# Attention pass: the Vector engine folds the Pool partial sums, and the per-head output sum runs one group earlier

A Trainium2 kernel in raw Bass, reviewed for correctness before it was run.

## The reference

~~~python
import numpy as np
import jax
import jax.numpy as jnp
def _softmax(x, axis=-1):
    return jax.nn.softmax(x, axis=axis)
def _gelu(x):
    return jax.nn.gelu(x, approximate=True)
def _silu(x):
    return jax.nn.silu(x)
def _sigmoid(x):
    return jax.nn.sigmoid(x)
def _layernorm(x, axis=-1, eps=1e-05):
    m = jnp.mean(x, axis=axis, keepdims=True)
    v = jnp.var(x, axis=axis, keepdims=True)
    return (x - m) / jnp.sqrt(v + eps)
def _scatter_add(tgt, idx, src, axis=0):
    return tgt.at[idx].add(src)
def _segment_sum(src, seg, n):
    return jax.ops.segment_sum(src, seg, n)
kernel_name = 'mk_perceiver_d1_seqx_r2_0ef1a9'
def setup_inputs(seed: int=0):
    np.random.seed(seed)
    _w = jnp.asarray
    def _rec_inputs():
        import jax
        import jax.numpy as jnp
        _rk = jax.random.key(seed)
        x = -0.0002928 + 1 * jax.random.normal(jax.random.fold_in(_rk, 1), (1, 512, 512), jnp.float32)
        _lenS = 512 - jax.random.randint(jax.random.fold_in(_rk, 7), (1,), 0, max(1, 512 // 4) + 1, jnp.int32)
        _lenS2 = 8192 - jax.random.randint(jax.random.fold_in(_rk, 8), (1,), 0, max(1, 8192 // 4) + 1, jnp.int32)
        _ctx_1024P = jax.random.normal(jax.random.fold_in(_rk, 11), (1, 16, 512), jnp.float32)
        _ctx_1024c = jax.random.dirichlet(jax.random.fold_in(_rk, 511), 0.3 * jnp.ones((16,), jnp.float32), (1, 8192))
        _ctx_1024t = jnp.einsum('bsk,bkd->bsd', _ctx_1024c, _ctx_1024P)
        _ctx_1024t = _ctx_1024t * jax.lax.rsqrt(jnp.mean(jnp.square(_ctx_1024t)) + 1e-12) * 0.953939
        ctx_1024 = -1.39393e-06 + 0.999914 * (_ctx_1024t + 0.3 * jax.random.normal(jax.random.fold_in(_rk, 611), (1, 8192, 512), jnp.float32))
        return (x, ctx_1024)
    x, ctx_1024 = _rec_inputs()
    def _L0_xattn_setup():
        import jax, jax.numpy as jnp
        import numpy as np
        D_MODEL = 512
        N_HEADS = 16
        key = jax.random.key(seed)
        ks = jax.random.split(key, 11)
        B, L, S, D = (2, 1024, 1024, D_MODEL)
        s = 1.0 / np.sqrt(D)
        return {'Q': jax.random.normal(ks[0], (B, L, D), jnp.float32), 'K': jax.random.normal(ks[1], (B, S, D), jnp.float32), 'V': jax.random.normal(ks[2], (B, S, D), jnp.float32), 'Wq': jax.random.normal(ks[3], (D, D), jnp.float32) * s, 'bq': jnp.zeros((D,), jnp.float32), 'Wk': jax.random.normal(ks[4], (D, D), jnp.float32) * s, 'bk': jnp.zeros((D,), jnp.float32), 'Wv': jax.random.normal(ks[5], (D, D), jnp.float32) * s, 'bv': jnp.zeros((D,), jnp.float32), 'We': jax.random.normal(ks[6], (D, D), jnp.float32) * s, 'be': jnp.zeros((D,), jnp.float32)}
    _L0_xattn_all = _L0_xattn_setup()
    _L0_xattn_in = {k: v for k, v in _L0_xattn_all.items() if k in ('Wq', 'bq', 'Wk', 'bk', 'Wv', 'bv', 'We', 'be')}
    del _L0_xattn_all
    def _L0_attn_setup():
        import jax, jax.numpy as jnp
        import numpy as np
        EPS = 1e-12
        key = jax.random.key(seed)
        k1, k2 = jax.random.split(key)
        b, n, d = (4, 2048, 512)
        x = jax.random.normal(k1, (b, n, d), dtype=jnp.float32)
        W_qkva = jax.random.normal(k2, (3 * d, d), dtype=jnp.float32) * 0.02
        gamma = jnp.ones((d,), dtype=jnp.float32)
        return {'x': x, 'W_qkva': W_qkva, 'gamma': gamma}
    _L0_attn_all = _L0_attn_setup()
    _L0_attn_in = {k: v for k, v in _L0_attn_all.items() if k in ('W_qkva', 'gamma')}
    del _L0_attn_all
    def _L0_ffn_setup():
        import jax, jax.numpy as jnp
        import numpy as np
        TOP_K = 4
        key = jax.random.key(seed)
        ks = jax.random.split(key, 6)
        B, S, H, I, E = (2, 512, 512, 512, 16)
        SD = I * 1
        s = 0.02
        return {'hidden_states': jax.random.normal(ks[0], (B, S, H), jnp.float32), 'gate_w': jax.random.normal(ks[1], (E, H), jnp.float32) * s, 'w1': jax.random.normal(ks[2], (E, I, H), jnp.float32) * s, 'w2': jax.random.normal(ks[3], (E, H, I), jnp.float32) * s, 'shared_gu': jax.random.normal(ks[4], (2 * SD, H), jnp.float32) * s, 'shared_down': jax.random.normal(ks[5], (H, SD), jnp.float32) * s}
    _L0_ffn_all = _L0_ffn_setup()
    _L0_ffn_in = {k: v for k, v in _L0_ffn_all.items() if k in ('gate_w', 'w1', 'w2', 'shared_gu', 'shared_down')}
    del _L0_ffn_all
    return {'x': x, 'ctx_1024': ctx_1024, 'L0_xattn_Wq': _L0_xattn_in['Wq'], 'L0_xattn_bq': _L0_xattn_in['bq'], 'L0_xattn_Wk': _L0_xattn_in['Wk'], 'L0_xattn_bk': _L0_xattn_in['bk'], 'L0_xattn_Wv': _L0_xattn_in['Wv'], 'L0_xattn_bv': _L0_xattn_in['bv'], 'L0_xattn_We': _L0_xattn_in['We'], 'L0_xattn_be': _L0_xattn_in['be'], 'L0_attn_W_qkva': _L0_attn_in['W_qkva'], 'L0_attn_gamma': _L0_attn_in['gamma'], 'L0_ffn_gate_w': _L0_ffn_in['gate_w'], 'L0_ffn_w1': _L0_ffn_in['w1'], 'L0_ffn_w2': _L0_ffn_in['w2'], 'L0_ffn_shared_gu': _L0_ffn_in['shared_gu'], 'L0_ffn_shared_down': _L0_ffn_in['shared_down']}
def reference(x, ctx_1024, L0_xattn_Wq, L0_xattn_bq, L0_xattn_Wk, L0_xattn_bk, L0_xattn_Wv, L0_xattn_bv, L0_xattn_We, L0_xattn_be, L0_attn_W_qkva, L0_attn_gamma, L0_ffn_gate_w, L0_ffn_w1, L0_ffn_w2, L0_ffn_shared_gu, L0_ffn_shared_down):
    import jax
    import jax.numpy as jnp
    def _L0_xattn_ref(Q, K, V, Wq, bq, Wk, bk, Wv, bv, We, be):
        import jax, jax.numpy as jnp
        import numpy as np
        D_MODEL = 512
        N_HEADS = 16
        B, L, D = Q.shape
        S = K.shape[1]
        H = N_HEADS
        E = D // H
        q = (Q @ Wq + bq).reshape(B, L, H, E)
        k = (K @ Wk + bk).reshape(B, S, H, E)
        v = (V @ Wv + bv).reshape(B, S, H, E)
        scale = 1.0 / np.sqrt(E)
        scores = jnp.einsum('blhe,bshe->bhls', q, k)
        A = jax.nn.softmax(scale * scores, axis=-1)
        out = jnp.einsum('bhls,bshd->blhd', A, v).reshape(B, L, H * E)
        return out @ We + be
    def _L0_attn_ref(x, W_qkva, gamma):
        import jax, jax.numpy as jnp
        import numpy as np
        EPS = 1e-12
        d = gamma.shape[0]
        scale = d ** 0.5
        norm = jnp.maximum(jnp.linalg.norm(x, axis=-1, keepdims=True), EPS)
        xn = x / norm * scale * gamma
        h = jnp.einsum('bnd,ed->bne', xn, W_qkva)
        q, kv, a = jnp.split(h, 3, axis=-1)
        a = jax.nn.sigmoid(a)
        def binop(e_i, e_j):
            a_i, kv_i = e_i
            a_j, kv_j = e_j
            return (a_j * a_i, a_j * kv_i + kv_j)
        _, y = jax.lax.associative_scan(binop, (a, kv), axis=1)
        return q * y
    def _L0_ffn_ref(hidden_states, gate_w, w1, w2, shared_gu, shared_down):
        import jax, jax.numpy as jnp
        import numpy as np
        TOP_K = 4
        orig_shape = hidden_states.shape
        H = orig_shape[-1]
        x = hidden_states.reshape(-1, H)
        T = x.shape[0]
        E = gate_w.shape[0]
        logits = x @ gate_w.T
        probs = jax.nn.softmax(logits, axis=-1)
        topv, topi = jax.lax.top_k(probs, TOP_K)
        topv = topv / jnp.sum(topv, axis=-1, keepdims=True)
        W = jnp.zeros((T, E), x.dtype).at[jnp.arange(T)[:, None], topi].set(topv)
        h = jax.nn.silu(jnp.einsum('th,eih->tei', x, w1))
        routed = jnp.einsum('tei,ehi,te->th', h, w2, W)
        gu = x @ shared_gu.T
        gate, up = jnp.split(gu, 2, axis=-1)
        shared = jax.nn.silu(gate) * up @ shared_down.T
        return (routed + shared).reshape(orig_shape)
    x = x + _L0_xattn_ref(_layernorm(x, axis=-1), ctx_1024, ctx_1024, L0_xattn_Wq, L0_xattn_bq, L0_xattn_Wk, L0_xattn_bk, L0_xattn_Wv, L0_xattn_bv, L0_xattn_We, L0_xattn_be)
    x = x + _L0_attn_ref(_layernorm(x, axis=-1), L0_attn_W_qkva, L0_attn_gamma)
    x = x + _L0_ffn_ref(_layernorm(x, axis=-1), L0_ffn_gate_w, L0_ffn_w1, L0_ffn_w2, L0_ffn_shared_gu, L0_ffn_shared_down)
    return x
_drawn_inputs = setup_inputs
def setup_inputs(seed=0):
    import zlib
    import numpy as np
    out = dict(_drawn_inputs(seed))
    spreads = {'L0_xattn_bq': (0.0, 0.362),
     'L0_xattn_bk': (0.0, 0.8),
     'L0_xattn_bv': (0.0, 0.1),
     'L0_xattn_be': (0.0, 0.1),
     'L0_attn_gamma': (1.0, 0.2)}
    factors = {}
    for name, (base, spread) in spreads.items():
        noise = np.random.default_rng([zlib.crc32(name.encode()), seed]).standard_normal(out[name].shape)
        drawn = base * np.exp(spread * noise) if base else spread * noise
        out[name] = jnp.asarray(drawn.astype(out[name].dtype))
    for name, factor in factors.items():
        out[name] = (out[name] * factor).astype(out[name].dtype)
    return out
~~~

## The kernel before

This version passed the check below.

Parts that the change does not touch are left out, as marked.

~~~python
from contextlib import ExitStack
import concourse.bass as bass
from concourse import mybir
F32 = mybir.dt.float32
F32R = mybir.dt.float32r
ALU = mybir.AluOpType
ACT = mybir.ActivationFunctionType
AX = mybir.AxisListType
P = 128
D = 512
KT = D // P
T = 512
TT = T // P
S = 8192
H = 16
E = D // H
HT = P // E
CH = 512
NCH = S // CH
KEYT = S // P
NG = KEYT // 4
QUARTERS = 4
QK = S // QUARTERS
NEXP = 16
TOPK = 4
LN_EPS = 1e-5
NORM_EPS = 1e-12
SCALE = float(E) ** -0.5
PASS1_GROUPS = 14
PASS1 = [("max", k // TT, k % TT) for k in range(NCH * TT)]
RING = (5, 6, 7)
ITEMS = len(PASS1) + 2
LATE_CHUNKS = (0, 1, NCH - 2, NCH - 1)
EARLY = (NCH - len(LATE_CHUNKS)) * TT
LATE = [(EARLY + n, ("max", LATE_CHUNKS[n // TT], n % TT)) for n in range(TT * len(LATE_CHUNKS))]
SUM = 4 * len(PASS1) // PASS1_GROUPS
SROWS = 3 * E + 2
PAIRS = KEYT // 2
SLOTS = 6
POOL_PAIRS = KEYT // 3
POOL_ADDS = POOL_PAIRS - 1
def slot_of(u, p):
    return (p + SLOTS // 2 * u) % SLOTS
def slot_before(u, p):
    for back in range(1, 2 * SLOTS):
        q = p - back
        if q >= 0 and slot_of(u, q) == slot_of(u, p) or q < 0 and slot_of(1 - u, q + PAIRS) == slot_of(u, p):
            return back, q % PAIRS
def pool_adds(p):
    return max([1] + [t // 3 for t in (2 * p, 2 * p + 1) if t % 3])
def number(n):
    return n + 1 if n >= SUM else n
def schedule(first, last):
    out = []
    n = len(PASS1)
    for g in range(NG):
        mine = [] if last else [("item", number(k)) + PASS1[k] for k in
                                range(min(n, g * n // PASS1_GROUPS), min(n, (g + 1) * n // PASS1_GROUPS))]
        cuts = [mine[0:1], mine[1:2], mine[2:3], mine[3:]]
        if g == 3 and not first:
            cuts[3] = cuts[3] + [("item", SUM, "sum", 0, 0)]
        if g == NG - 1 and not last:
            cuts[1] = cuts[1] + [("item", ITEMS - 1, "neg", 0, 0)]
        pv = [("pv", (g - 1) % NG, b) for b in range(2)] if g > 0 or not first else []
        out += [("st", g, 0)] + cuts[0] + [("st", g, 1)] + cuts[1] + cuts[2] + pv + cuts[3]
    return out
def ring_at(h, k):
    banks, bank = len(RING), k % len(RING)
    if isinstance(h, int) and h == H - 1:
        k = bank
    left_out = [number(n) for n in range(EARLY)] + [SUM, ITEMS + SUM]
    if isinstance(h, int) and h < 1:
        left_out = [n for n in left_out if n < (h + 1) * ITEMS + k]
    return ((h + 1) * ITEMS + k - len(left_out),
            (h + 1) * (ITEMS // banks) + k // banks - len([n for n in left_out if n % banks == bank]), bank)
def wait(eng, sem, value):
    if isinstance(value, int) and value <= 0:
        return
    eng.wait_ge(sem, value)
def perceiver_program(nc, x, ctxT, wq, bq, wk, bk, wv, bv, we, be, w_qkvaT, gamma, gate_wT, w1T, w2T,
                      sguT, sdownT, out):
    def rows(ap):
        return ap.rearrange("(k p) n -> p k n", p=P)
    kh_d = nc.dram_tensor("kh_scratch", (D, S), F32, kind="Internal").ap()
    kl_d = nc.dram_tensor("kl_scratch", (D, S), F32, kind="Internal").ap()
    qh_d = nc.dram_tensor("qh_scratch", (D, T), F32, kind="Internal").ap()
    ql_d = nc.dram_tensor("ql_scratch", (D, T), F32, kind="Internal").ap()
    v_d = nc.dram_tensor("v_scratch", (H, P, KEYT * E), F32, kind="Internal").ap()
    att_d = nc.dram_tensor("att_scratch", (D, T), F32, kind="Internal").ap()
    den_d = nc.dram_tensor("den_scratch", (D, T), F32, kind="Internal").ap()
    with ExitStack() as whole:
        def alloc(ctx):
            return (lambda name, shape, dt=F32: ctx.enter_context(nc.sbuf_tensor(name, shape, dt)))
        def sem(name):
            return whole.enter_context(nc.semaphore(name))
        sb = alloc(whole)
        psum = whole.enter_context(nc.psum_tensor("psum", [P, 8, 512], F32))
        X = sb("X", [P, TT, D])
        XN = sb("XN", [P, TT, D])
        AH = sb("AH", [P, KT, T], F32R)
        AL = sb("AL", [P, KT, T], F32R)
# ... lines 102 to 130 left out
        def inverse_root_dve(eng):
# ... lines 132 to 136 left out
            link(eng, eng.scalar_tensor_tensor(out=t0[:, :], in0=sd[:, :], scalar=0.5, in1=t0[:, :],
                                               op0=ALU.mult, op1=ALU.add))
            link(eng, eng.reciprocal(rs[:, :], t0[:, :]))
        adds = [0]
        def row_moments_dve(eng, add=None):
            for t in range(TT):
                if add is not None:
                    adds[0] += 1
                    add(t).then_inc(dve_added, 1)
                    eng.wait_ge(dve_added, adds[0])
                ins = eng.bn_stats(stats[:, t, :], X[:, t, :])
# ... lines 148 to 150 left out
            link(eng, ins)
        def layer_norm_dve(eng, add=None):
            row_moments_dve(eng, add)
            eng.tensor_scalar(ve[:, :], mv[:, :, 1], LN_EPS, None, ALU.add).then_inc(dve_ve, 1)
            inverse_root_dve(eng)
            for t in range(TT):
# ... lines 157 to 173 left out
        def product3(eng, bank_ap, lh, ll, rh, rl, m=None, ready=None):
            n = 0
            for k in range(KT):
                if ready is not None:
                    eng.wait_ge(ready[0], ready[2] + k + 1)
                    eng.wait_ge(ready[1], ready[2] + k + 1)
# ... lines 180 to 183 left out
        with ExitStack() as ctx:
# ... lines 185 to 197 left out
            FIRST = 7
            VBANK = (4, 5, 6, 4)
            WQ, WK, WV = range(3)
            ORDER = (WK, WV, WQ)
# ... lines 202 to 227 left out
            def _(eng):
# ... lines 229 to 241 left out
                def load_chunks(i, keys):
                    for u in range(2):
# ... lines 244 to 246 left out
                        if keys:
                            eng.wait_ge(s_kvst, 48 * (i * 2 + u - 1))
                            for part, src in enumerate((kh_d, kh_d, kl_d)):
                                eng.dma_start(kfirst[part * E:(part + 1) * E, u, :].bitcast(F32),
                                              src[0:E, bass.ds((i * 2 + u - 2) * CH, CH)]).then_inc(s_kf[u], 16)
                load_chunks(1, keys=False)
                with eng.Fori(2, NCH // 2) as i:
                    load_chunks(i, keys=True)
            @block.gpsimd
            def _(eng):
# ... lines 257 to 273 left out
            def _(eng):
# ... lines 275 to 277 left out
                def split(i, u):
# ... lines 279 to 281 left out
                    eng.activation(chi[:, u, :, :], craw[:, u, :, :], ACT.Copy).then_inc(act_ch, 1)
                def chunk(i, u, last=False, queries=False):
                    c = i * 2 + u
                    if not last:
                        split(i + u, 1 - u)
                    wait(eng, s_kvst, 48 * c)
# ... lines 288 to 310 left out
                high_w(WQ)
                chunk(0, 1, queries=True)
                for m in range(KT):
                    eng.wait_ge(pe_q, KT)
# ... lines 315 to 326 left out
                chunk(NCH // 2 - 1, 0)
                chunk(NCH // 2 - 1, 1, last=True)
                eng.wait_ge(s_kvst, 48 * NCH)
            @block.tensor
            def _(eng):
                def keys(c, u):
                    for m in range(KT):
                        wait(eng, dve_kl, 4 * (c - 1) + m + 1)
                        product3(eng, psum[:, m, :], wh[:, WK, :, :], wl[:, WK, :, :], chi[:, u, :, :], clo[:, u, :, :],
                                 slice(m * P, (m + 1) * P)).then_inc(pe_k, 1)
                def values(i, u, first=True):
                    c = i * 2 + u
                    for t in range(4):
                        if first:
# ... lines 341 to 343 left out
                            eng.matmul(psum[:, FIRST, :], qfirst[:, t * P:(t + 1) * P], kfirst[:, u, :],
                                       start=True, stop=True).then_inc(first_ready, 1)
                        wait(eng, dve_v, 4 * c + 1 if t == 3 else 4 * (c - 1) + (t + 1 if t else 4))
                        product3(eng, psum[:, VBANK[t], :], chi[:, u, :, :], clo[:, u, :, :], wh[:, WV, :, :],
                                 wl[:, WV, :, :], slice(t * P, (t + 1) * P)).then_inc(pe_v, 1)
                def chunk(i, u, first=True):
                    c = i * 2 + u
                    eng.wait_ge(act_ch, c + 1)
# ... lines 352 to 360 left out
                eng.wait_ge(pool_wl, 2)
                values(0, 0, first=False)
                eng.wait_ge(act_ch, 2)
                eng.wait_ge(dve_cl, 2)
# ... lines 365 to 368 left out
                transpose_pe(eng, 0)
                values(0, 1, first=False)
                eng.wait_ge(act_hi, KT)
                eng.wait_ge(dve_lo, KT)
# ... lines 373 to 377 left out
                eng.wait_ge(dve_q, KT)
                chunk(1, 0, first=False)
                chunk(1, 1, first=False)
                eng.wait_ge(s_qf, 48)
                chunk(2, 0)
# ... lines 383 to 387 left out
            def _(eng):
                def split(c, u):
                    eng.wait_ge(act_ch, c + 1)
                    eng.tensor_tensor(clo[:, u, :, :], craw[:, u, :, :], chi[:, u, :, :].bitcast(F32), ALU.subtract)\
                       .then_inc(dve_cl, 1)
                def chunk(i, u, last=False, queries=False, first=True):
                    c = i * 2 + u
                    if not last:
                        split(c + 1, 1 - u)
                    for m in range(KT):
                        eng.wait_ge(act_kh, 4 * c + m + 1)
                        eng.scalar_tensor_tensor(out=klo[:, m, :], in0=psum[:, m, :], scalar=bcol[:, 1, m:m + 1],
                                                 in1=khi[:, m, :].bitcast(F32), op0=ALU.add, op1=ALU.subtract)\
                           .then_inc(dve_kl, 1)
                    if queries:
# ... lines 403 to 407 left out
                    for t in range(4):
# ... lines 409 to 413 left out
                        eng.tensor_tensor(vsb[:, :, t, :], psum[:, VBANK[t], :].rearrange("p (h e) -> p h e", e=E),
                                          brow[:, 0, :].rearrange("p (h e) -> p h e", e=E), ALU.add)\
                           .then_inc(dve_v, 1)
                split(0, 0)
                eng.wait_ge(s_kv_bias, 16 * 2)
                chunk(0, 0, first=False)
                eng.wait_ge(s_x, 16)
                layer_norm_dve(eng)
                chunk(0, 1, queries=True, first=False)
                eng.wait_ge(s_small, 16 * 3)
                for m in range(KT):
                    eng.wait_ge(pe_q, m + 1)
                    eng.tensor_scalar(q32[:, m, :], psum[:, m, :], bcol[:, 0, m:m + 1], SCALE,
                                      ALU.add, ALU.mult).then_inc(dve_q, 1)
                for m in range(KT):
                    eng.wait_ge(act_qh, m + 1)
                    eng.tensor_tensor(AL[:, m, :], q32[:, m, :], AH[:, m, :].bitcast(F32), ALU.subtract)\
                       .then_inc(dve_ql, 1)
                chunk(1, 0, first=False)
                chunk(1, 1, first=False)
                with eng.Fori(2, NCH // 2 - 1) as i:
                    chunk(i, 0)
                    chunk(i, 1)
                chunk(NCH // 2 - 1, 0)
                chunk(NCH // 2 - 1, 1, last=True)
        with ExitStack() as ctx:
            sb2 = alloc(ctx)
            ks = [sb2(f"ks{n}", [P, S], F32R) for n in range(2)]
            qmax = [sb2(f"qmax{n}", [P, T], F32R) for n in range(2)]
            qexp = [sb2(f"qexp{n}", [P, T], F32R) for n in range(2)]
            vh = [sb2(f"vh{n}", [P, KEYT, E]) for n in range(2)]
            prob = sb2("prob", [P, 2 * SLOTS, T])
            pool_sum = [sb2(f"pool_sum{n}", [P, 2, T]) for n in range(2)]
            ones = sb2("ones", [P, E])
            sel = sb2("sel", [P, 2 * E])
            m4 = sb2("m4", [P, TT])
            nm = sb2("nm", [P, TT, E], F32R)
            xd = sb2("xd", [P, KT, T])
            osb = sb2("osb", [P, T])
            att = [sb2(f"att{n}", [2 * E, T]) for n in range(2)]
            const_c = sem("const_c")
            s_kq = [[sem(f"s_k{n}q{q}") for q in range(QUARTERS)] for n in range(2)]
            s_q1 = [sem(f"s_q1_{n}") for n in range(2)]
            s_q2 = [sem(f"s_q2_{n}") for n in range(2)]
            s_vh = [sem(f"s_vh{n}") for n in range(2)]
            st_ready = sem("st_ready")
            exp_done = sem("exp_done")
            pv_done = sem("pv_done")
            pool_added = sem("pool_added")
            ring_ready = sem("ring_ready")
            ring_free = [sem(f"ring_free{n}") for n in range(len(RING))]
            nm_zero = sem("nm_zero")
            nm_ready = sem("nm_ready")
            max_step = sem("max_step")
            sums_out = sem("sums_out")
            last_sums = sem("last_sums")
            s_xt = sem("s_xt")
            inverted = sem("inverted")
            s_attst = [sem(f"s_attst{n}") for n in range(2)]
            def taken(eng, at):
                eng.wait_ge(ring_free[at[2]], at[1] + 1)
            OUT = 4
            block = ctx.enter_context(nc.Block())
            def head_rows(ap, h):
                return ap[bass.ds(h * E, E), :]
            @block.sync
            def _(eng):
                def load_quarter(h, n, q):
                    cols = slice(q * QK, (q + 1) * QK)
                    for part, src in enumerate((kh_d, kh_d, kl_d)):
                        eng.dma_start(ks[n][part * E:(part + 1) * E, cols].bitcast(F32), head_rows(src, h)[:, cols])\
                           .then_inc(s_kq[n][q], 16)
                def load_q(h, tile, s):
                    for part, src in enumerate((qh_d, ql_d, qh_d)):
                        eng.dma_start(tile[part * E:(part + 1) * E, :].bitcast(F32), head_rows(src, h))\
                           .then_inc(s, 16)
                def load_v(h, n):
                    eng.dma_start(vh[n][:, :, :].rearrange("p t e -> p (t e)"), v_d[h, :, :]).then_inc(s_vh[n], 16)
                load_q(0, qmax[0], s_q1[0])
                load_quarter(0, 0, 0)
                load_quarter(0, 0, QUARTERS - 1)
                load_q(0, qexp[0], s_q2[0])
                load_q(1, qmax[1], s_q1[1])
                load_quarter(1, 1, 0)
# ... lines 498 to 502 left out
                def store(h, u):
                    taken(eng, ring_at(h + 1, SUM))
                    eng.dma_start(head_rows(att_d, h), att[u][0:E, :]).then_inc(s_attst[u], 16)
                    eng.dma_start(head_rows(den_d, h), att[u][E:2 * E, :]).then_inc(s_attst[u], 16)
                def load_outputs(xt, xd, heads, part):
                    for n in range(2):
                        eng.wait_ge(s_attst[n], 16 + 32 * len(range(n, heads, 2)))
                    eng.dma_start(xt, part(att_d)).then_inc(s_xt, 16)
                    eng.dma_start(xd, part(den_d)).then_inc(s_xt, 16)
                def step(i, u, first=False, has_next=True, has_next2=True):
                    h = i * 2 + u
                    if has_next2:
                        eng.wait_ge(nm_ready, h + 1)
                        load_q(h + 2, qmax[u], s_q1[u])
                    if has_next:
                        wait(eng, pv_done, PAIRS * h)
                        load_q(h + 1, qexp[1 - u], s_q2[1 - u])
                        load_v(h + 1, 1 - u)
                    if not has_next:
                        load_outputs(XN[:, 0:KT - 1, :], xd[:, 0:KT - 1, :], (KT - 1) * HT, lambda ap: rows(ap)[:, 0:KT - 1, :])
                    if not first:
                        store(h - 1, 1 - u)
                    if not has_next:
                        done = (HT - 1) * E
                        load_outputs(XN[0:done, KT - 1, :], xd[0:done, KT - 1, :], H - 1, lambda ap: ap[D - P:D - P + done, :])
                    if has_next2:
                        for q in range(QUARTERS):
                            eng.wait_ge(st_ready, PAIRS * h + PAIRS // QUARTERS * (q + 1))
                            load_quarter(h + 2, u, q)
                step(0, 0, first=True)
                step(0, 1)
                with eng.Fori(1, H // 2 - 1) as i:
                    step(i, 0)
                    step(i, 1)
                step(H // 2 - 1, 0, has_next2=False)
                step(H // 2 - 1, 1, has_next=False, has_next2=False)
            @block.gpsimd
            def _(eng):
                eng.memset(ones[:, :], 1.0).then_inc(const_c, 1)
                eng.memset(sel[:, :], 0.0).then_inc(const_c, 1)
                for j in range(4):
# ... lines 544 to 550 left out
                eng.wait_ge(const_c, 8)
                def step(h, u, use_over=True):
                    for k in range(1, POOL_PAIRS):
                        if k == 1 and use_over:
                            taken(eng, ring_at(h - 1, SUM))
                        eng.wait_ge(exp_done, h * PAIRS + (3 * k + 2) // 2 + 1)
                        tiles = [(3 * n + 1 + SLOTS * u) % (2 * SLOTS) for n in (0, k)]
# ... lines 558 to 560 left out
                        else:
                            so_far = pool_sum[u][:, :, :]
                            eng.wait_ge(pool_added, h * POOL_ADDS + k - 1)
                        eng.tensor_tensor(pool_sum[u][:, :, :], so_far, pair, ALU.add).then_inc(pool_added, 1)
                step(0, 0, use_over=False)
                step(1, 1, use_over=False)
                with eng.Fori(1, H // 2) as i:
                    step(i * 2, 0)
                    step(i * 2 + 1, 1)
            @block.scalar
            def _(eng):
                def copy_out(h):
                    eng.wait_ge(pv_done, PAIRS * (h + 1))
                    eng.activation(osb[:, :], psum[:, OUT, :], ACT.Copy).then_inc(sums_out, 1)
                def step(h, u, first=False):
                    for p in range(PAIRS):
                        eng.wait_ge(st_ready, h * PAIRS + p + 1)
                        back, q = slot_before(u, p)
                        wait(eng, pv_done, h * PAIRS + p - back + 1)
                        if not (first and back > p):
                            eng.wait_ge(pool_added, (h * POOL_ADDS - (POOL_ADDS if back > p else 0)) + pool_adds(q))
                        at, b = 2 * slot_of(u, p), p % 2
                        eng.activation(prob[:, at:at + 2, :], psum[:, 2 * b:2 * b + 2, :], ACT.Exp).then_inc(exp_done, 1)
                        if p == 1 and not first:
                            copy_out(h - 1)
                step(0, 0, first=True)
                step(1, 1)
                with eng.Fori(1, H // 2) as i:
                    step(i * 2, 0)
                    step(i * 2 + 1, 1)
                copy_out(H - 1)
            @block.tensor
            def _(eng):
                def item(e, at, n, use=None, h=None):
                    _, _, kind, kc, qt = e
                    quarter, rest = divmod(kc, NCH // QUARTERS)
                    if kind == "max" and qt == 0 and rest == 0:
                        if quarter == 0:
                            eng.wait_ge(s_q1[n], 48 * use + 48)
                        eng.wait_ge(s_kq[n][quarter], 48 * use + 48)
                    if kind == "neg":
                        eng.wait_ge(nm_ready, h + 2)
                    if kind == "sum":
                        eng.wait_ge(sums_out, h)
                        eng.wait_ge(pool_added, h * POOL_ADDS)
                    bank = RING[at[2]]
                    wait(eng, ring_free[at[2]], at[1])
                    if kind == "neg":
                        for t in range(TT):
                            ins = eng.matmul(psum[3 * E:P, bank, t * P:(t + 1) * P], nm[:, t, :].bitcast(F32),
                                             ident[:, :], start=True, stop=True, tile_position=(0, 3 * E))
                    elif kind == "sum":
                        for j in range(2):
                            eng.matmul(psum[j * E:(j + 1) * E, bank, :], sel[:, j * E:(j + 1) * E], osb[:, :],
                                       start=True, stop=(j == 0), tile_position=(0, j * E))
                        for t in range(2):
                            ins = eng.matmul(psum[E:2 * E, bank, :], ones[:, :], pool_sum[n][:, t, :],
                                             start=False, stop=(t == 1), tile_position=(0, E))
                    else:
                        ins = eng.matmul(psum[:, bank, :], qmax[n][0:3 * E, qt * P:(qt + 1) * P],
                                         ks[n][0:3 * E, kc * CH:(kc + 1) * CH], start=True, stop=True)
                    ins.then_inc(ring_ready, 1)
                def summed(h, u, g, b):
                    p = 2 * g + b
                    eng.wait_ge(exp_done, h * PAIRS + p + 1)
                    for n in (2 * p, 2 * p + 1):
                        tile = prob[:, 2 * slot_of(u, p) + n % 2, :]
                        shares = [(n % 3, vh[u][:, n, :], n < 3, n >= KEYT - 3)]
                        if n % 3 == 0:
                            shares.append((3, ones[:, :], n == 0, n == KEYT - 1))
                        for j, left, start, stop in shares:
                            ins = eng.matmul(psum[j * E:(j + 1) * E, OUT, :], left, tile, start=start, stop=stop,
                                             tile_position=(0, j * E))
                    ins.then_inc(pv_done, 1)
                def step(i, u, first=False, last=False):
                    h = i * 2 + u
                    eng.wait_ge(s_q2[u], 48 * i + 48)
                    eng.wait_ge(s_vh[u], 16 * i + 16)
                    taken(eng, ring_at(-1 if first else h - 1, ITEMS - 1))
                    for e in schedule(first, last):
                        if e[0] == "st":
                            _, g, b = e
                            wait(eng, exp_done, h * PAIRS + 2 * g + b - 1)
                            for t in range(2):
                                key = (4 * g + 2 * b + t) * P
                                if first and key % QK == 0:
                                    eng.wait_ge(s_kq[0][key // QK], 48)
                                ins = eng.matmul(psum[:, 2 * b + t, :], ks[u][0:SROWS, key:key + P], qexp[u][0:SROWS, :],
                                                 start=True, stop=True)
                            ins.then_inc(st_ready, 1)
                        elif e[0] == "pv":
# ... lines 652 to 654 left out
                            else:
                                if g == 0 and b == 0:
                                    wait(eng, sums_out, h)
                                summed(h, u, g, b)
                        else:
                            item(e, ring_at(h, e[1]), 1 - u, i + u, h)
                for k, it in LATE:
                    if it[1:] == (NCH - 2, 0):
                        eng.wait_ge(s_kq[0][QUARTERS - 1], 48)
                    item(("item", number(k)) + it, ring_at(-1, number(k)), 0, 0, -1)
                item(("item", ITEMS - 1, "neg", 0, 0), ring_at(-1, ITEMS - 1), 0, h=-1)
                eng.wait_ge(const_c, 8)
                step(0, 0, first=True)
                step(0, 1)
                with eng.Fori(1, H // 2 - 1) as i:
                    step(i, 0)
                    step(i, 1)
                step(H // 2 - 1, 0)
                step(H // 2 - 1, 1, last=True)
                summed(H - 1, 1, NG - 1, 0)
                summed(H - 1, 1, NG - 1, 1)
                eng.wait_ge(sums_out, H)
                eng.wait_ge(pool_added, H * POOL_ADDS)
                for j in range(2):
                    eng.matmul(psum[P - E:P, j, :], sel[:, j * E:(j + 1) * E], osb[:, :], start=True, stop=(j == 0),
                               tile_position=(0, P - E))
                for t in range(2):
                    ins = eng.matmul(psum[P - E:P, 1, :], ones[:, :], pool_sum[1][:, t, :], start=False, stop=(t == 1),
                                     tile_position=(0, P - E))
                ins.then_inc(last_sums, 1)
            @block.vector
            def _(eng):
                eng.memset(nm[:, :, :].bitcast(F32), 0.0).then_inc(nm_zero, 1)
                for n in range(2):
                    eng.memset(att[n][:, :], 0.0).then_inc(s_attst[n], 16)
                def take(e, at, n, stores=None):
                    _, _, kind, kc, qt = e
                    src = psum[:, RING[at[2]], :]
                    eng.wait_ge(ring_ready, at[0] + 1)
                    if kind == "max":
                        ins = eng.tensor_reduce(mx[:, qt, kc:kc + 1], src, AX.X, ALU.max)
                    elif kind == "neg":
                        ins = eng.tensor_copy(qexp[n][3 * E:SROWS, :], psum[3 * E:SROWS, RING[at[2]], :])
                    else:
                        eng.wait_ge(s_attst[n], 32 * stores + 16)
                        ins = eng.tensor_copy(att[n][:, :], src[0:2 * E, :])
                    ins.then_inc(ring_free[at[2]], 1)
                def negate_max(h):
                    for k in range(len(RING)):
                        taken(eng, ring_at(h - 1, ITEMS - 2 - k))
                    eng.tensor_reduce(m4[:, :], mx[:, :, :], AX.X, ALU.max).then_inc(max_step, 1)
                    eng.wait_ge(max_step, 2 * h + 1)
                    eng.tensor_scalar(nm[:, :, 0], m4[:, :], -1.0, None, ALU.mult).then_inc(max_step, 1)
                    eng.wait_ge(max_step, 2 * h + 2)
                    eng.scalar_tensor_tensor(out=nm[:, :, 1], in0=m4[:, :], scalar=-1.0,
                                             in1=nm[:, :, 0].bitcast(F32), op0=ALU.mult, op1=ALU.subtract)\
                       .then_inc(nm_ready, 1)
                def step(i, u, first=False, last=False):
                    h = i * 2 + u
                    for e in schedule(first, last):
                        if e[0] == "item":
                            if e[2] == "neg":
                                negate_max(h + 1)
                            take(e, ring_at(h, e[1]), 1 - u, i + u - 1)
                eng.wait_ge(nm_zero, 1)
                for k, it in LATE:
                    take(("item", number(k)) + it, ring_at(-1, number(k)), 0)
                negate_max(0)
                take(("item", ITEMS - 1, "neg", 0, 0), ring_at(-1, ITEMS - 1), 0)
                step(0, 0, first=True)
                step(0, 1)
                with eng.Fori(1, H // 2 - 1) as i:
                    step(i, 0)
                    step(i, 1)
                step(H // 2 - 1, 0)
                step(H // 2 - 1, 1, last=True)
                def divide(xt, outputs, xd, denominators, n):
                    eng.reciprocal(xd, denominators).then_inc(inverted, 1)
                    eng.wait_ge(inverted, n)
                    eng.tensor_tensor(xt, outputs, xd, ALU.mult)
                eng.wait_ge(s_xt, 32)
                for k in range(KT - 1):
                    divide(XN[:, k, :], XN[:, k, :], xd[:, k, :], xd[:, k, :], k + 1)
                eng.wait_ge(s_xt, 64)
                most, rest = (XN[0:P - E, KT - 1, :], xd[0:P - E, KT - 1, :]), (XN[P - E:P, KT - 1, :], xd[P - E:P, KT - 1, :])
                divide(most[0], most[0], most[1], most[1], KT)
                eng.wait_ge(last_sums, 1)
                divide(rest[0], psum[P - E:P, 0, :], rest[1], psum[P - E:P, 1, :], KT + 1)
        with ExitStack() as ctx:
            sb3 = alloc(ctx)
            raw = [sb3(f"raw{n}", [P, KT, D]) for n in range(2)]
            bh = [sb3(f"bh{n}", [P, KT, D], F32R) for n in range(4)]
            bl = [sb3(f"bl{n}", [P, KT, D], F32R) for n in range(4)]
            gate = sb3("gate", [P, KT, T])
            y = sb3("y", [P, KT, T])
            hf = sb3("hf", [P, KT, T])
            hh = [sb3(f"hh{n}", [P, KT, T], F32R) for n in range(2)]
            hl = [sb3(f"hl{n}", [P, KT, T], F32R) for n in range(2)]
            graw = sb3("graw", [P, KT, NEXP])
            gh = sb3("gh", [P, KT, NEXP], F32R)
            gl = sb3("gl", [P, KT, NEXP], F32R)
            ss = sb3("ss", [P, TT])
# ... lines 757 to 792 left out
            NS = 6
            WA, WKV, WQ, SG, SU, SD = range(NS)
# ... lines 795 to 798 left out
            OUT_WE, OUT_A, OUT_KV, OUT_Q = TT, 2 * TT, 3 * TT, 4 * TT
            OUT_LOG, OUT_G, OUT_U, OUT_D = 4 * TT + 1, 5 * TT + 1, 6 * TT + 1, 7 * TT + 1
# ... lines 801 to 844 left out
            def _(eng):
# ... lines 846 to 880 left out
                def silu(e, u):
                    wait(eng, dve_hl, KT * e)
                    wait(eng, pe_y, TT * (e - 1))
                    if isinstance(e, int) and e == 1:
                        eng.wait_ge(pe_out, OUT_D)
                    for m in range(KT):
# ... lines 887 to 891 left out
                silu(0, 0)
                def expert(e, u, w1=True):
                    if w1:
                        split_hi(eng, (NS + 3) % 2, W1[u], e + (NS + 3) // 2, pe_h, KT * (e + 1))
                    r, use = (NS % 2, e + (NS + 4) // 2) if w1 else ((NS + 3) % 2, e + (NS + 3) // 2)
                    if isinstance(e, int) and e == 0:
                        split_hi(eng, r, W2[1 - u], use, pe_out, OUT_D)
                    else:
# ... lines 900 to 903 left out
                with eng.Fori(1, NEXP // 2 - 1) as i:
                    expert(i * 2, 0)
                    expert(i * 2 + 1, 1)
                expert(NEXP - 2, 0, w1=False)
            @block.tensor
            def _(eng):
# ... lines 910 to 944 left out
                def first(e, u):
# ... lines 946 to 950 left out
                    for m in range(KT):
                        wait(eng, act_silu, KT * (e - 1) + m + 1)
                        ins = product3(eng, psum[:, m, :], bh[W1[u]], bl[W1[u]], AH, AL, slice(m * P, (m + 1) * P))
                        ins.then_inc(pe_h, 1)
                def second(e, u, last=False):
                    eng.wait_ge(pool_bl, e * 2 + NS + 3 - (1 if last else 0))
                    eng.wait_ge(dve_hl, KT * (e + 1))
# ... lines 958 to 968 left out
                for t in range(TT):
                    product3(eng, psum[:, 4 + t, :], hh[1], hl[1], h_, l_, slice(t * P, (t + 1) * P),
                             ready=(act_hs, dve_hs, 0)).then_inc(pe_out, 1)
                def expert(e, u, last=False):
                    if not last:
                        first(e + 1, 1 - u)
# ... lines 975 to 983 left out
            def _(eng):
# ... lines 985 to 997 left out
                row_moments_dve(eng, add_projection)
                eng.tensor_scalar(ve[:, :], mv[:, :, 1], LN_EPS, None, ALU.add).then_inc(dve_ve, 1)
                inverse_root_dve(eng)
                link(eng, eng.tensor_copy(lr[:, :], rs[:, :]))
# ... lines 1002 to 1063 left out
                for t in range(TT):
                    eng.wait_ge(pe_out, OUT_U + t + 1)
                    eng.tensor_tensor(X[:, t, :], X[:, t, :], psum[:, 4 + t, :], ALU.add).then_inc(dve_x3, 1)
                def split(e, u):
                    for m in range(KT):
                        eng.wait_ge(act_hh, KT * e + m + 1)
                        eng.tensor_tensor(hl[u][:, m, :], hf[:, m, :], hh[u][:, m, :].bitcast(F32), ALU.subtract)\
                           .then_inc(dve_hl, 1)
                def expert(e, u, last=False):
                    if not last:
                        split(e + 1, 1 - u)
                    for t in range(TT):
# ... lines 1076 to 1080 left out
                        eng.scalar_tensor_tensor(out=X[:, t, :], in0=psum[:, 4 + t, :],
                                                 scalar=wt[:, t, :][:, bass.ds(e, 1)], in1=X[:, t, :],
                                                 op0=ALU.mult, op1=ALU.add).then_inc(dve_acc, 1)
                split(0, 0)
                expert(0, 0)
# ... lines 1086 to 1091 left out
def kernel(**inputs):
# ... lines 1093 to 1113 left out
    for name, a in laid_out.items():
        a = np.ascontiguousarray(a)
        arrays[name + "_dram"] = a
        args.append(nc.dram_tensor(name + "_dram", a.shape, mybir.dt.from_np(a.dtype), kind="ExternalInput").ap())
    args.append(nc.dram_tensor("out_dram", (T, D), F32, kind="ExternalOutput").ap())
# ... lines 1119 to 1122 left out
~~~

## The change

The Pool engine leaves a two-column running sum of the exponentials in `pool_sum`, which TensorE used to reduce with two `ones` matmuls per head. The change adds a Vector-engine step, `fold`, that adds the second column into the first. TensorE then needs one matmul per head, ordered by a new semaphore `folded`. The "sum" item also moves from the end of group 3 to the end of group 2, with `SUM` recomputed to match, so that each head's outputs leave earlier.

~~~diff
--- before.py
+++ after.py
@@ -32,9 +32,9 @@
 ITEMS = len(PASS1) + 2
 LATE_CHUNKS = (0, 1, NCH - 2, NCH - 1)
 EARLY = (NCH - len(LATE_CHUNKS)) * TT
 LATE = [(EARLY + n, ("max", LATE_CHUNKS[n // TT], n % TT)) for n in range(TT * len(LATE_CHUNKS))]
-SUM = 4 * len(PASS1) // PASS1_GROUPS
+SUM = 3 * len(PASS1) // PASS1_GROUPS
 SROWS = 3 * E + 2
 PAIRS = KEYT // 2
 SLOTS = 6
 POOL_PAIRS = KEYT // 3
@@ -56,9 +56,9 @@
     for g in range(NG):
         mine = [] if last else [("item", number(k)) + PASS1[k] for k in
                                 range(min(n, g * n // PASS1_GROUPS), min(n, (g + 1) * n // PASS1_GROUPS))]
         cuts = [mine[0:1], mine[1:2], mine[2:3], mine[3:]]
-        if g == 3 and not first:
+        if g == 2 and not first:
             cuts[3] = cuts[3] + [("item", SUM, "sum", 0, 0)]
         if g == NG - 1 and not last:
             cuts[1] = cuts[1] + [("item", ITEMS - 1, "neg", 0, 0)]
         pv = [("pv", (g - 1) % NG, b) for b in range(2)] if g > 0 or not first else []
@@ -459,8 +459,9 @@
             st_ready = sem("st_ready")
             exp_done = sem("exp_done")
             pv_done = sem("pv_done")
             pool_added = sem("pool_added")
+            folded = sem("folded")
             ring_ready = sem("ring_ready")
             ring_free = [sem(f"ring_free{n}") for n in range(len(RING))]
             nm_zero = sem("nm_zero")
             nm_ready = sem("nm_ready")
@@ -472,8 +473,9 @@
             s_attst = [sem(f"s_attst{n}") for n in range(2)]
             def taken(eng, at):
                 eng.wait_ge(ring_free[at[2]], at[1] + 1)
             OUT = 4
+            FOLD_AT = ("st", 2, 1)
             block = ctx.enter_context(nc.Block())
             def head_rows(ap, h):
                 return ap[bass.ds(h * E, E), :]
             @block.sync
@@ -601,9 +603,9 @@
                     if kind == "neg":
                         eng.wait_ge(nm_ready, h + 2)
                     if kind == "sum":
                         eng.wait_ge(sums_out, h)
-                        eng.wait_ge(pool_added, h * POOL_ADDS)
+                        eng.wait_ge(folded, h)
                     bank = RING[at[2]]
                     wait(eng, ring_free[at[2]], at[1])
                     if kind == "neg":
                         for t in range(TT):
@@ -612,11 +614,10 @@
                     elif kind == "sum":
                         for j in range(2):
                             eng.matmul(psum[j * E:(j + 1) * E, bank, :], sel[:, j * E:(j + 1) * E], osb[:, :],
                                        start=True, stop=(j == 0), tile_position=(0, j * E))
-                        for t in range(2):
-                            ins = eng.matmul(psum[E:2 * E, bank, :], ones[:, :], pool_sum[n][:, t, :],
-                                             start=False, stop=(t == 1), tile_position=(0, E))
+                        ins = eng.matmul(psum[E:2 * E, bank, :], ones[:, :], pool_sum[n][:, 0, :],
+                                         start=False, stop=True, tile_position=(0, E))
                     else:
                         ins = eng.matmul(psum[:, bank, :], qmax[n][0:3 * E, qt * P:(qt + 1) * P],
                                          ks[n][0:3 * E, kc * CH:(kc + 1) * CH], start=True, stop=True)
                     ins.then_inc(ring_ready, 1)
@@ -673,15 +674,14 @@
                 step(H // 2 - 1, 1, last=True)
                 summed(H - 1, 1, NG - 1, 0)
                 summed(H - 1, 1, NG - 1, 1)
                 eng.wait_ge(sums_out, H)
-                eng.wait_ge(pool_added, H * POOL_ADDS)
+                eng.wait_ge(folded, H)
                 for j in range(2):
                     eng.matmul(psum[P - E:P, j, :], sel[:, j * E:(j + 1) * E], osb[:, :], start=True, stop=(j == 0),
                                tile_position=(0, P - E))
-                for t in range(2):
-                    ins = eng.matmul(psum[P - E:P, 1, :], ones[:, :], pool_sum[1][:, t, :], start=False, stop=(t == 1),
-                                     tile_position=(0, P - E))
+                ins = eng.matmul(psum[P - E:P, 1, :], ones[:, :], pool_sum[1][:, 0, :], start=False, stop=True,
+                                 tile_position=(0, P - E))
                 ins.then_inc(last_sums, 1)
             @block.vector
             def _(eng):
                 eng.memset(nm[:, :, :].bitcast(F32), 0.0).then_inc(nm_zero, 1)
@@ -708,11 +708,17 @@
                     eng.wait_ge(max_step, 2 * h + 2)
                     eng.scalar_tensor_tensor(out=nm[:, :, 1], in0=m4[:, :], scalar=-1.0,
                                              in1=nm[:, :, 0].bitcast(F32), op0=ALU.mult, op1=ALU.subtract)\
                        .then_inc(nm_ready, 1)
+                def fold(h, n):
+                    eng.wait_ge(pool_added, (h + 1) * POOL_ADDS)
+                    eng.tensor_tensor(pool_sum[n][:, 0, :], pool_sum[n][:, 0, :], pool_sum[n][:, 1, :], ALU.add)\
+                       .then_inc(folded, 1)
                 def step(i, u, first=False, last=False):
                     h = i * 2 + u
                     for e in schedule(first, last):
+                        if e == FOLD_AT and not first:
+                            fold(h - 1, 1 - u)
                         if e[0] == "item":
                             if e[2] == "neg":
                                 negate_max(h + 1)
                             take(e, ring_at(h, e[1]), 1 - u, i + u - 1)
@@ -731,8 +737,9 @@
                 def divide(xt, outputs, xd, denominators, n):
                     eng.reciprocal(xd, denominators).then_inc(inverted, 1)
                     eng.wait_ge(inverted, n)
                     eng.tensor_tensor(xt, outputs, xd, ALU.mult)
+                fold(H - 1, 1)
                 eng.wait_ge(s_xt, 32)
                 for k in range(KT - 1):
                     divide(XN[:, k, :], XN[:, k, :], xd[:, k, :], xd[:, k, :], k + 1)
                 eng.wait_ge(s_xt, 64)
~~~

## The check

The check is the build for the chip, then a run in the instruction-level simulator with its race detector on. The run must end, and the outputs must be finite and agree with the reference within bounds. The ways it can end:

A. it passes
B. a data race: two accesses to the same memory (SBUF, PSUM or DRAM) that nothing orders, a PSUM bank conflict among them
C. a semaphore race: a wait that different increments can meet, or an increment or clear that is not ordered with a wait and can change what the wait sees
D. deadlock or hang: instructions wait on each other for ever, whether the build finds the cycle, the simulator stops, or the run times out
E. NaN or inf turns up in an output or on the way
F. wrong values: finite, but they differ from the reference by more than the check allows
G. a read of memory that was never written or still holds another tile's data, or an access out of bounds
H. the build refuses the kernel: no space, an operand or instruction that the hardware rules do not allow, or a check of the builder such as low-precision accumulation
I. the chip stops the program with an error

## The review, before the run

**Order of ring items.** `SUM = 3 * 64 // 14 = 13`. Groups 0 to 2 hold items 0–3, 4–8 and 9–12, so 13 maxima precede the sum. `cuts[3]` of group 2 ends with number 13, and group 3 starts with `number(13) = 14`. TensorE and VectorE walk the same `schedule`, so order and numbering agree for every full head.

**Ring counts in the middle heads.** `left_out` is {0..48, 79}, 50 entries, 17 of them on bank 1. `ring_at(1, 13)` gives a free count of 44 + 4 − 17 = 31. The actual bank-1 takes before it are 6 + 21 + 4 = 31, which agrees. Pool and sync use this count through `taken(eng, ring_at(..., SUM))`.

**Ring counts in the last head.** This place deserves the least trust. With `last=True`, `mine` is empty and there is no "neg", so the sum is the only item of head 15. `ring_at` handles that head with `if isinstance(h, int) and h == H - 1: k = bank`. The collapsed `k` is a correct offset for `ring_ready` only when the bank is 0. The old `SUM = 18` gave 18 % 3 = 0. The new one gives 13 % 3 = 1.

- Increments of `ring_ready`, one per `item`:
  - 16 late items and one neg before head 0: 17.
  - Head 0: 64 + neg = 65.
  - Heads 1 to 14: 14 × 66 = 924.
  - Head 15: 1.
  - Total: 1007.
- `ring_at(15, 13)[0]` = 16 × 66 + 1 − 50 = 1007. `take` runs `eng.wait_ge(ring_ready, at[0] + 1)`, which needs 1008.
- Before the change: 1056 + 0 − 50 = 1006, a wait for 1007, met exactly.

TensorE itself gets through this item. Its bank-1 wait is 352 + 0 − 17 = 335, and exactly 335 takes have been made. It issues the sum and raises `ring_ready` to 1007. No later `item` call exists, and no other instruction increments that semaphore, so VectorE never passes the wait.

The stall spreads to other engines. `store(14, 0)` on sync waits for `ring_free[1]` to reach 336, which only that `take` can supply. VectorE never reaches `fold(H - 1, 1)`, so TensorE stays at `eng.wait_ge(folded, H)` with 15. This is the unsatisfiable semaphore wait that the Trainium skill's "Debugging Trainium Hangs" lists as a kernel-level cause of hangs.

**`pool_sum`.** Pool writes it. `fold` waits for `pool_added` at `(h + 1) * POOL_ADDS`, and TensorE waits for `folded` at `h`. Pool reuses the buffer only after `taken(eng, ring_at(h - 1, SUM))`, which follows TensorE's read. The index `1 - u` agrees in `fold` and `item`. Safe.

**`folded` count.** Heads 1 to 15 call `fold(0..14)`, and the tail call makes 16. One engine increments it. The intended count is right, but the last call is unreachable.

**Cycle through `fold` in the middle heads.** Pool's last add of head h−1 needs only that head's exponentials and an older sum. VectorE blocking at `("st", 2, 1)` closes no cycle.

**`osb`.** `copy_out(h - 1)` follows pair 1 of head h and the final PV work of head h−1 issued in group 0. The sum at the end of group 2 waits for `sums_out`. The next overwrite needs later `pv_done` counts. Safe.

**PSUM accumulation.** The `j == 1` selector matmul starts its group, and the single `ones` matmul follows with `start=False, stop=True` on the same rows. Nothing comes between them on that bank. Safe.

**`att`.** The `s_attst` wait is unchanged. Safe.

**Shapes and numerics.** `fold` is an in-place fp32 add of `[P, T]` operands that both start at partition 0. Adding the columns before the ones reduction changes only rounding. Nothing here should be refused by the build.

Chances: A 2%, B 2%, C 1%, D 93%, E 0.5%, F 0.5%, G 0.5%, H 0.4%, I 0.1%.

Forecast: D.

## The result

The version deadlocked.

~~~text
DeadlockException: Deadlock detected!
simulate(): machine quiescent with 17 timeline(s) still parked — deadlock:
  core 0 I-2002: parked on SemWait { wait: SyncWait { sync_type: semaphore, id: 162, ant_name: Some("ring_free1"), wait_mode: sem_ge_imm, wait_value: Some(336), wait_reg: None }, receive_overhead_ns: 0 }
  core 0 I-5551: parked on DeviceAcquire { device: Engine { engine: PE, component: WAIT_STAGE }, role: OTHER, parts: DeviceParts { mask: 65535, mode: 0 } }
  core 0 I-5551: parked on SemWait { wait: SyncWait { sync_type: semaphore, id: 159, ant_name: Some("folded"), wait_mode: sem_ge_imm, wait_value: Some(16), wait_reg: None }, receive_overhead_ns: 29 }
  core 0 I-5552: parked on DeviceAcquire { device: Engine { engine: PE, component: WAIT_STAGE }, role: OTHER, parts: DeviceParts { mask: 65535, mode: 0 } }
  core 0 I-5553: parked on DeviceAcquire { device: Engine { engine: PE, component: WAIT_STAGE }, role: OTHER, parts: DeviceParts { mask: 65535, mode: 0 } }
  core 0 I-6626: parked on SemWait { wait: SyncWait { sync_type: semaphore, id: 160, ant_name: Some("ring_ready"), wait_mode: sem_ge_imm, wait_value: Some(1008), wait_reg: None }, receive_overhead_ns: 11 }
  core 0 I-6651: parked on DeviceAcquire { device: Engine { engine: PE, component: WAIT_STAGE }, role: OTHER, parts: DeviceParts { mask: 65535, mode: 0 } }
  core 0 I-6654: parked on SemWait { wait: SyncWait { sync_type: semaphore, id: 97, ant_name: Some("barrier_Pool_Activation_PE_DVE_SP_release"), wait_mode: sem_ge_imm, wait_value: Some(1), wait_reg: None }, receive_overhead_ns: 4 }
  core 0 I-6662: parked on SemWait { wait: SyncWait { sync_type: semaphore, id: 96, ant_name: Some("barrier_Pool_Activation_PE_DVE_SP_gather"), wait_mode: sem_ge_imm, wait_value: Some(4), wait_reg: None }, receive_overhead_ns: 8 }
  The program has branches, so an instruction said to be still to come may never run.
  Core 0: DVE is stuck at I-6626 (EventSemaphore, just before kernel.py:700): ring_ready (Sem160) is 1007 and must be >= 1008. Everything found on this core that adds to it has run; PE I-5367 (Matmult, kernel.py:618) is the last in program order.
  Core 0: ACT is stuck at I-6654 (EventSemaphore, just before kernel.py:856): barrier_Pool_Activation_PE_DVE_SP_release (Sem97) is 0 and must be >= 1. PL I-6663 (EventSemaphore, just before kernel.py:839) would add 4, but comes 1 instruction after I-6662, where PL is stuck; 1 more instruction would add to it.
[cut]
~~~

## The repair

A later version passed the same check. Against the failing version:

~~~diff
--- before.py
+++ after.py
@@ -27,19 +27,19 @@
 NORM_EPS = 1e-12
 SCALE = float(E) ** -0.5
 PASS1_GROUPS = 14
 PASS1 = [("max", k // TT, k % TT) for k in range(NCH * TT)]
 RING = (5, 6, 7)
 ITEMS = len(PASS1) + 2
 LATE_CHUNKS = (0, 1, NCH - 2, NCH - 1)
 EARLY = (NCH - len(LATE_CHUNKS)) * TT
 LATE = [(EARLY + n, ("max", LATE_CHUNKS[n // TT], n % TT)) for n in range(TT * len(LATE_CHUNKS))]
-SUM = 3 * len(PASS1) // PASS1_GROUPS
+SUM = 4 * len(PASS1) // PASS1_GROUPS
 SROWS = 3 * E + 2
 PAIRS = KEYT // 2
 SLOTS = 6
 POOL_PAIRS = KEYT // 3
 POOL_ADDS = POOL_PAIRS - 1
 def slot_of(u, p):
     return (p + SLOTS // 2 * u) % SLOTS
 def slot_before(u, p):
     for back in range(1, 2 * SLOTS):
@@ -51,19 +51,19 @@
 def number(n):
     return n + 1 if n >= SUM else n
 def schedule(first, last):
     out = []
     n = len(PASS1)
     for g in range(NG):
         mine = [] if last else [("item", number(k)) + PASS1[k] for k in
                                 range(min(n, g * n // PASS1_GROUPS), min(n, (g + 1) * n // PASS1_GROUPS))]
         cuts = [mine[0:1], mine[1:2], mine[2:3], mine[3:]]
-        if g == 2 and not first:
+        if g == 3 and not first:
             cuts[3] = cuts[3] + [("item", SUM, "sum", 0, 0)]
         if g == NG - 1 and not last:
             cuts[1] = cuts[1] + [("item", ITEMS - 1, "neg", 0, 0)]
         pv = [("pv", (g - 1) % NG, b) for b in range(2)] if g > 0 or not first else []
         out += [("st", g, 0)] + cuts[0] + [("st", g, 1)] + cuts[1] + cuts[2] + pv + cuts[3]
     return out
 def ring_at(h, k):
     banks, bank = len(RING), k % len(RING)
     if isinstance(h, int) and h == H - 1:
@@ -468,19 +468,19 @@
             max_step = sem("max_step")
             sums_out = sem("sums_out")
             last_sums = sem("last_sums")
             s_xt = sem("s_xt")
             inverted = sem("inverted")
             s_attst = [sem(f"s_attst{n}") for n in range(2)]
             def taken(eng, at):
                 eng.wait_ge(ring_free[at[2]], at[1] + 1)
             OUT = 4
-            FOLD_AT = ("st", 2, 1)
+            FOLD_AT = ("st", 3, 1)
             block = ctx.enter_context(nc.Block())
             def head_rows(ap, h):
                 return ap[bass.ds(h * E, E), :]
             @block.sync
             def _(eng):
                 def load_quarter(h, n, q):
                     cols = slice(q * QK, (q + 1) * QK)
                     for part, src in enumerate((kh_d, kh_d, kl_d)):
                         eng.dma_start(ks[n][part * E:(part + 1) * E, cols].bitcast(F32), head_rows(src, h)[:, cols])\
~~~

## Which parts matter

Each of these was run through the same check:

- only the part of the repair at lines 36 to 36 (from `SUM = 3 * len(PASS1) // PASS1_GROUPS`) of the failing version: deadlocked, as before
- only the part of the repair at lines 60 to 60 (from `if g == 2 and not first:`) of the failing version: deadlocked, as before
- only the part of the repair at lines 477 to 477 (from `FOLD_AT = ("st", 2, 1)`) of the failing version: deadlocked, as before
- the repair without its part at lines 36 to 36 (from `SUM = 3 * len(PASS1) // PASS1_GROUPS`) of the failing version: deadlocked, as before
- the repair without its part at lines 60 to 60 (from `if g == 2 and not first:`) of the failing version: deadlocked, as before
- the repair without its part at lines 477 to 477 (from `FOLD_AT = ("st", 2, 1)`) of the failing version: passed the check

## Why

**The fault.** The change sets `SUM = 3 * len(PASS1) // PASS1_GROUPS`, which is 13; before it was 18. The last head runs `schedule` with `last=True`, so the sum is its only ring item. `ring_at` handles that head with `k = bank`, where `bank` is `k % len(RING)`. The position it returns starts from `(h + 1) * ITEMS + k`. Only the sum is issued there, so the right offset is 0. 18 % 3 is 0 and 13 % 3 is 1, so the position is now one too high.

The increments of `ring_ready`, one per `item` call, are:
- 16 late items and one neg: 17.
- Head 0, which has no sum: 65.
- Heads 1 to 14: 14 × 66 = 924.
- Head 15: 1.

The total is 1007. VectorE asks for `ring_at(15, 13)[0] + 1` = 16 × 66 + 1 − 50 + 1 = 1008. The message agrees: `ring_ready` is 1007, must be at least 1008, and every instruction that adds to it has run. Line 618 is the sum's `ones` matmul, and line 700 is the copy into `att` in `take`.

**The other waiters.**
- TensorE issues head 15's sum, because its bank-1 wait of 335 is met by exactly 335 takes. It then reaches `eng.wait_ge(folded, H)`.
- VectorE's code order is `fold(14, 0)`, then the sum's `take`, then `fold(H - 1, 1)`. It is stuck at the middle one, so `folded` stays at 15 and TensorE waits for 16.
- Sync, in `store(14, 0)`, waits for `ring_free1` to reach 336. Only the stuck `take` would supply that increment.
- ACT and Pool have finished their work in this block and are parked at a barrier.

**The repair.** Two lines matter, and only together: `SUM` back to 4 × 64 // 14 = 18, and `if g == 3 and not first:`. Either one left out deadlocks. The third, `FOLD_AT = ("st", 3, 1)`, is not needed, because the repair without it passed. With the sum in group 3, a fold at `("st", 2, 1)` still comes before it.

The messages of the partial runs are not printed, so these accounts are arithmetic. Each stops in head 1, before the original fault could be reached.
- `SUM` = 18 with the sum left in group 2 puts item 18 ahead of items 13 to 17. With the fold left at `("st", 2, 1)`, TensorE waits for 32 frees of bank 0 with 31 made, and the missing one is item 15, later in its own code. With the fold moved to group 3 as well (the repair without its part at line 60), TensorE stops sooner, at `eng.wait_ge(folded, h)`, because VectorE's `take` of item 18 comes before the fold.
- `SUM` = 13 with the sum in group 3 puts item 13 behind items 14 to 18. TensorE stops at item 16, waiting for 32 frees of bank 1 with 31 made.
- The `FOLD_AT` line alone puts VectorE's `take` of the sum before the `fold`. TensorE waits for `folded` before issuing that sum, while VectorE waits for that sum before folding.

So the partial runs show that `SUM` and the group must agree. They do not isolate the remainder by 3. The tool's 1007 against 1008, set beside the count above, points to it; 336 is the right value, which the stuck `take` never supplies.

**Cure or not.** The repair really removes the impossible wait for this placement. `k = bank` stays as it was and remains correct only when `SUM % 3 == 0`.

A smaller repair that keeps group 2 would have `ring_at` return offset 0 in its first value for head `H - 1`, leaving the bank and the per-bank count alone. This was not run, so the evidence does not settle whether the group 2 placement would then pass the whole check.

## On a chip

The kernel would hang on a chip too, because no instruction left in the program can raise `ring_ready` from 1007 to 1008. This rests on the counts in the code and on the Trainium skill's page "Debugging Trainium Hangs", which lists an unsatisfiable semaphore wait as a cause of kernel hangs.

## The review in hindsight

The review forecast D and named the cause. The step that decided it was to treat the last head apart from the middle ones. It read `k = bank` as "a correct offset for `ring_ready` only when the bank is 0", and then set both sides in numbers: 1007 increments against a wait for 1008.

Working out the old value as well, 1007 against 1007, showed why the earlier version had passed with the same helper. The run confirmed the consequences it listed: sync waiting for `ring_free[1]` at 336, and TensorE waiting for `folded` at 16. No flaw was found in its reasoning.

## What to carry to other kernels

When a constant that numbers an item in a ring changes, recompute every semaphore count that uses it, and do the first and last trips separately. A special case for the last trip may hold only for one remainder by the number of banks, as `k = bank` did for 18 but not for 13. Set the total of increments beside the largest wait. When an item moves, its number and its place in the schedule must move together, and any step that the item's issuing engine waits for must stay ahead of the item's `take` in the other engine's code.
